# A change to a kernel

A Trainium2 kernel in Tile. Each change is traced through the code before it is run; then its result is given, and at the end why.

## The inputs

The reference program's inputs, by name, type and shape:

~~~text
L0_attn_x: float32 [2, 1024, 128]
L0_attn_ln_scale: float32 [128]
L0_attn_ln_bias: float32 [128]
L0_attn_wq: float32 [128, 128]
L0_attn_wk: float32 [128, 128]
L0_attn_wv: float32 [128, 128]
L0_ffn_gate_W: float32 [128, 8]
L0_ffn_W1: float32 [8, 128, 64]
L0_ffn_b1: float32 [8, 64]
L0_ffn_W2: float32 [8, 64, 128]
L0_ffn_b2: float32 [8, 128]
L0_ffn_Ws1: float32 [128, 64]
L0_ffn_bs1: float32 [64]
L0_ffn_Ws2: float32 [64, 128]
L0_ffn_bs2: float32 [128]
L0_ffn_route_scale: float32 []
L1_attn_Wq: float32 [128, 1024]
L1_attn_Wk: float32 [128, 512]
L1_attn_Wv: float32 [128, 512]
L1_attn_Wo: float32 [1024, 128]
L1_ffn_scale: float32 [128]
L1_ffn_gate_w: float32 [16, 128]
L1_ffn_gate_b: float32 [16]
L1_ffn_mlp1_w: float32 [16, 256, 128]
L1_ffn_mlp1_b: float32 [16, 256]
L1_ffn_mlp2_w: float32 [16, 128, 128]
L1_ffn_mlp2_b: float32 [16, 128]
~~~

## The kernel

This version passes the check below. Parts that the changes do not touch are left out, as marked.

~~~python
import math
from collections import Counter, defaultdict
from itertools import islice
from contextlib import ExitStack, contextmanager
import concourse.bass as bass
import concourse.tile as tile
from concourse import mybir
from concourse.masks import make_identity
F32 = mybir.dt.float32
F32R = mybir.dt.float32r
I32 = mybir.dt.int32
AF = mybir.ActivationFunctionType
ALU = mybir.AluOpType
AX = mybir.AxisListType
PE = mybir.EngineType.PE
PSUM = bass.MemoryType.PSUM
DRAM = bass.MemoryType.DRAM
D = 128
B = 2
T = 1024
NCHUNK = 4
CH = 512
TPC = 4
ORDER = """
# ... lines 25 to 28 left out
APART = (3, 7, 14, 15, 22, 23, 26, 27, 30, 31)
INV_SQRT_D = 1.0 / float(D) ** 0.5
def cols(t, w=128):
    return slice(t * w, (t + 1) * w)
def run(*gens):
    for g in gens:
        for _ in g:
            pass
class Side:
    def __init__(self, net=None):
        self.q = []
        self.net = net
    def add(self, gen):
        self.q.append(gen)
    def step(self, n=1):
        while n > 0 and self.q:
            with ExitStack() as ctx:
                if self.net is not None:
                    for ins in self.net.marks.values():
                        ctx.enter_context(self.net.tc.issue_after(ins.ins))
                if next(self.q[0], self) is self:
                    self.q.pop(0)
                else:
                    n -= 1
    def drain(self):
        while self.q:
            self.step()
class Net:
    def __init__(self, tc, aps):
        self.tc = tc
        self.nc = tc.nc
        self.a = aps
    def pool(self, ctx, name, bufs=1, space=None, side=None):
        kw = {} if space is None else {"space": space}
        if space is not DRAM:
            kw["reuse_waits"] = "tile"
        if side is not None:
            kw["side"] = side
        return ctx.enter_context(self.tc.tile_pool(name=name, bufs=bufs, **kw))
    def setup(self, ctx):
        nc = self.nc
        self.marks = {}
        self.fronts = set()
        self.nx = Counter()
        self.psu = None
        self.early = True
        self.const = self.pool(ctx, "const")
        self.small = self.pool(ctx, "small", 4)
        self.tok = self.pool(ctx, "tok", 2)
        self.hl = self.pool(ctx, "hl", 1)
        self.dram = self.pool(ctx, "dram", 2, DRAM)
        self.pst = self.pool(ctx, "pst", 3, PSUM)
        self.psy = self.pool(ctx, "psy", 1, PSUM)
        self.x = [self.const.tile([128, TPC, D], F32, name=f"x_{c}") for c in range(NCHUNK)]
        xin = self.a["x"].rearrange("(c t p) d -> c p t d", p=128, t=TPC)
        self.load_x = lambda c: nc.sync.dma_start(out=self.x[c], in_=xin[c])
        self.load_x(0)
        self.load_x(1)
        self.ident = self.const.tile([128, 128], F32, name="ident")
        make_identity(nc, self.ident)
        ones = self.tok.tile([128, CH], F32, tag="xT", name="ones")
        nc.vector.memset(ones, 1.0)
        self.zero = self.const.tile([128, 1], F32, name="zero")
        nc.vector.memset(self.zero, 0.0)
        self.ones_r = self.const.tile([128, 128], F32R, name="ones_r")
        nc.vector.tensor_copy(self.ones_r, ones[:, 0:128])
        self.ones = ones
    def pt(self, shape, name):
        return self.pst.tile(shape, F32, tag="t", name=name)
    def rsqrt(self, v, n, name):
        nc = self.nc
        y = self.small.tile([128, n], F32, tag="rsy", name=f"rs_{name}")
        w = self.small.tile([128, n], F32, tag="rsw", name=f"rw_{name}", bufs=1)
        nc.vector.tensor_single_scalar(w.bitcast(I32), v.bitcast(I32), 1, ALU.logical_shift_right)
        nc.vector.tensor_scalar(y.bitcast(I32), w.bitcast(I32), -1.0, float(0x5F3759DF), ALU.mult, ALU.add)
        for _ in range(3):
            nc.vector.tensor_mul(w, y, y)
            nc.vector.scalar_tensor_tensor(w, w, -0.5, v, ALU.mult, ALU.mult)
            nc.vector.scalar_tensor_tensor(y, w, 1.5, y, ALU.add, ALU.mult)
        return y
    def stats(self, srcs, name):
        nc = self.nc
        n = len(srcs)
        st = self.small.tile([128, n, nc.vector.BN_STATS_DIM], F32, tag="bnst", name=f"bs_{name}", bufs=1)
        mv = self.small.tile([128, n, 2], F32, tag="bnmv", name=f"mv_{name}", bufs=2)
        for i, src in enumerate(srcs):
            nc.vector.bn_stats(st[:, i, :], src)
            nc.vector.bn_aggr(mv[:, i, :], st[:, i, :])
            if i % 2 == 1:
                yield
        return mv
    def layer_norm(self, dsts, srcs, name, mul=1.0, eps=1e-5):
        nc = self.nc
        n = len(srcs)
        mv = yield from self.stats(srcs, name)
        v = self.small.tile([128, n], F32, tag="rsv", name=f"rv_{name}")
        nc.vector.tensor_scalar(v, mv[:, :, 1], mul, eps, ALU.mult, ALU.add)
        rs = self.rsqrt(v, n, name)
        yield
        for i in range(n):
            nc.vector.tensor_scalar(
                dsts[i], srcs[i], mv[:, i, 0:1], rs[:, i : i + 1], ALU.subtract, ALU.mult
            )
            if i % 2 == 1:
                yield
    def split(self, dst, src, lo=None):
        nc = self.nc
        k = nc.scalar.copy(dst[0], src)
        self.low_part = (lo or nc.vector).tensor_sub(dst[1], src, dst[0].bitcast(F32))
        return k
    def mm3(self, out, lhs, rhs, start=True, stop=True):
        for i, (l, r) in enumerate(((0, 0), (0, 1), (1, 0))):
            self.nc.tensor.matmul(out, lhsT=lhs[l], rhs=rhs[r], start=start and i == 0, stop=stop and i == 2)
    def transposes(self, dst, src):
        for t in range(TPC):
            self.nc.tensor.transpose(dst[:, cols(t)], src[:, t, :], self.ident)
    def attn0(self, ctx, cb, side_plan):
        nc, a = self.nc, self.a
        NG = 4
        wp = self.pool(ctx, "a0w")
        self.hot_r = wp.tile([128, CH], F32R, name="hot_r")
        nc.vector.tensor_copy(self.hot_r, self.ones)
        big = [self.pool(cb, "a0b0", side="right"), self.pool(ctx, "a0b1")]
        wk = self.pool(ctx, "a0wk", 2)
        ptp = self.pool(ctx, "a0pt", 8)
        ps_s = self.ps_s = self.pool(ctx, "a0s", 2, PSUM)
        def weight(name):
            return [wp.tile([128, 128], F32, name=name)] + [
                wp.tile([128, 128], F32R, name=f"{name}{i}") for i in range(2)
            ]
        wq, wk_, wq0, wk0 = (weight(x) for x in ("wq", "wk", "wq0s", "wk0s"))
        wv = wp.tile([128, 128], F32, name="wv")
        lnT = wp.tile([128, 2], F32, name="lnT")
        hm = wp.tile([128, 5], F32, name="hmask")
        mexp = [wp.tile([128, TPC, 128], F32R, name=f"mexp{i}") for i in range(2)]
        id_r = [wp.tile([128, 128], F32R, name=f"id_r{i}") for i in range(2)]
        lnsb = wp.tile([128, 2, D], F32, name="lnsb")
        ld = nc.sync.dma_start
        zero = self.zero
        ld(out=wq0[0], in_=a["a0wq0"])
        ld(out=wk0[0], in_=a["a0wk0"])
        ld(out=lnT, in_=a["a0lnT"])
        ld(out=hm, in_=a["hmask"])
        ld(out=wk_[0], in_=a["a0wk"])
        ld(out=wq[0], in_=a["a0wq"])
        ld(out=wv, in_=a["a0wv"])
        self.load_x(2)
        self.load_x(3)
        for w in (wq0, wk0):
            self.split(w[1:], w[0], nc.gpsimd)
        KS = [big[b].tile([128, NG, T], F32R, name=f"KS_{b}") for b in range(B)]
        V = [[big[b].tile([128, 4, 16, 32], F32, name=f"V_{b}_{i}") for i in range(2)] for b in range(B)]
        scratch = {}
        for k, c in [(0, 0), (1, 0), (1, 1), (0, 1), (1, 2), (1, 3), (0, 2), (0, 3)]:
            scratch[c, k] = self.dram.tile([NG, 4, 32, CH], F32, tag="a0d", name=f"{'qk'[k]}d_{c}", bufs=8)
        def ones_rows(cks):
            for c, k in cks:
                nc.sync.dma_start(out=scratch[c, k][:, :, 24:32, :], in_=self.hot_r.bitcast(F32))
            yield
        run(ones_rows(scratch))
# ... lines 189 to 192 left out
        def constants():
            with behind("lo"):
                for b in range(B):
                    for i in range(2):
                        nc.gpsimd.memset(V[b][i][:, :, :, 8:9], 1.0)
                nc.gpsimd.tensor_copy(id_r[0], self.ident)
                nc.gpsimd.tensor_scalar_mul(id_r[1], self.ident, hm[:, 4:5])
            for x in mexp:
                nc.scalar.copy(x.rearrange("p t r -> p (t r)"), zero.to_broadcast([128, CH]))
            yield
        xns, xTs = {}, {}
        after = {}
        def behind(name):
            return self.tc.issue_after(after[name].ins)
        def ln_stats(cs):
            n = TPC * len(cs)
            st = self.small.tile([128, n, nc.vector.BN_STATS_DIM], F32, tag="bnst", name=f"bs_a0_{cs[0]}", bufs=1)
            mv = self.small.tile([128, n, 2], F32, tag="bnmv", name=f"mv_a0_{cs[0]}", bufs=2)
            for i, c in enumerate(cs):
                for t in range(TPC):
                    k = i * TPC + t
                    nc.vector.bn_stats(st[:, k, :], self.x[c][:, t, :])
                    nc.vector.bn_aggr(mv[:, k, :], st[:, k, :])
                yield mv
        def ln_scale(cs, mv):
            n = TPC * len(cs)
            v = self.small.tile([128, n], F32, tag="rsv", name=f"rv_a0_{cs[0]}")
            nc.vector.tensor_scalar(v, mv[:, :, 1], 1.000001, 1e-11, ALU.mult, ALU.add)
            rs = self.rsqrt(v, n, f"a0_{cs[0]}")
            nm = self.small.tile([128, n], F32, tag="rsn", name=f"rn_a0_{cs[0]}", bufs=2)
            after["nm"] = nc.vector.scalar_tensor_tensor(nm, mv[:, :, 0], -1.0, rs, ALU.mult, ALU.mult)
            for i, c in enumerate(cs):
                lnp[c] = (mv, rs, nm, i * TPC)
        lnp = {}
        def prep_xn(c, act=range(TPC)):
            mv, rs, nm, k = lnp[c]
            xn = xns[c] = self.tok.tile([128, TPC, D], F32, tag="xn", name=f"xn0_{c}")
# ... lines 230 to 239 left out
        def prep_x0(c):
            tp = self.pt([128, CH], f"tp0_{c}")
            self.transposes(tp, xns[c])
            xT = self.tok.tile([128, CH], F32, tag="xT", name=f"xT0_{c}")
            xh = [self.hl.tile([128, CH], F32R, tag=f"fh{k}", name=f"xT{k}_{c}", bufs=3) for k in range(2)]
            self.marks["L"] = nc.scalar.activation(xh[0], tp, AF.Identity, bias=lnT[:, 1:2], scale=lnT[:, 0:1])
            nc.vector.tensor_scalar(xT, tp, lnT[:, 0:1], lnT[:, 1:2], ALU.mult, ALU.add)
            after["x"] = nc.vector.tensor_sub(xh[1], xT, xh[0].bitcast(F32))
            xTs[c] = (xT, xh)
            yield
        def prep_x(c, lo=None):
            tp = self.pt([128, CH], f"tp0_{c}")
            self.transposes(tp, xns[c])
            xT = self.tok.tile([128, CH], F32, tag="xT", name=f"xT0_{c}")
            self.marks["L"] = nc.scalar.activation(xT, tp, AF.Identity, bias=lnT[:, 1:2], scale=lnT[:, 0:1])
            yield
            xh = [self.hl.tile([128, CH], F32R, tag=f"fh{k}", name=f"xT{k}_{c}", bufs=3) for k in range(2)]
            self.marks["L"] = self.split(xh, xT, lo)
            after["lo"] = self.low_part
            xTs[c] = (xT, xh)
            yield
        def prep_q(c):
            p = self.pt([128, CH], f"pq_{c}")
            self.mm3(p, wq[1:], xTs[c][1])
            hl = [wk.tile([128, CH], F32R, tag=f"hl{k}", name=f"q{k}_{c}", bufs=4 - k) for k in range(2)]
            self.marks["L"] = self.split(hl, p)
            store(hl, (0, 0, 1), c, 0)
            if c == 0:
                loads.append((self.u0, lambda: qload(c)))
            yield
        def qload(c):
            if c > 0:
                QM[c] = wk.tile([128, NG, CH], F32R, tag="QM", name=f"QM_{c}")
            bands(QM[c], scratch[c, 0], 0 if c else 1)
        def banded(dst, w, c, k):
            p = self.pt([128, CH], f"pb{k}_{c}")
            for l, r in ((0, 0), (1, 0)):
                nc.tensor.matmul(p, lhsT=w[1 + l], rhs=xTs[c][1][r], start=l == 0, stop=False)
            return lambda: banded_low(p, dst, w, c, k)
        def banded_low(p, dst, w, c, k):
            nc.tensor.matmul(p, lhsT=w[1], rhs=xTs[c][1][1], start=False, stop=True)
            t = wk.tile([128, CH], F32R, tag="bt", name=f"bt{k}_{c}")
            self.marks["L"] = nc.scalar.activation(t, p, AF.Identity, bias=hm[:, 2 * k + 1 : 2 * k + 2], scale=hm[:, 2 * k : 2 * k + 1])
            after["b"] = nc.vector.tensor_sub(dst, p, t.bitcast(F32))
        def store(hl, order, c, k):
            d = scratch[c, k]
            for i, w in enumerate(order):
                self.marks["D"] = nc.sync.dma_start(out=d[:, :, 8 * i : 8 * i + 8, :], in_=hl[w].bitcast(F32))
            return d
        def bands(dst, d, g0):
            nc.sync.dma_start(out=dst[:, g0:].bitcast(F32), in_=d[g0:].rearrange("g j r t -> (j r) g t"))
        def prep_k(c):
            p = self.pt([128, CH], f"pk_{c}")
            self.mm3(p, wk_[1:], xTs[c][1])
            hl = [wk.tile([128, CH], F32R, tag=f"hl{k}", name=f"k{k}_{c}", bufs=4 - k) for k in range(2)]
            self.marks["L"] = self.split(hl, p)
            d = store(hl, (0, 1, 0), c, 1)
            (loads if c < 2 else late).append(
                (self.u0, lambda: bands(KS[c // 2][:, :, cols(c % 2, CH)], d, 1 if c < 2 else 0))
            )
            yield
        loads, late = [], []
        def prep_v(c):
            xT = xTs[c][0]
            p = self.pt([128, CH], f"pv_{c}")
            for t in range(TPC):
                nc.tensor.matmul(p[:, cols(t)], lhsT=xT[:, cols(t)], rhs=wv, start=True, stop=True)
            self.marks["L"] = nc.scalar.copy(
                V[c // 2][c % 2][:, :, :, 0:8], p.rearrange("p (t h d) -> p t h d", t=4, h=16)
            )
            yield
        def prep_res(c):
            xn = xns[c]
            with ExitStack() as ctx:
                ctx.enter_context(behind("lo"))
                nc.gpsimd.tensor_mul(xn, xn, lnsb[:, 0:1, :].to_broadcast([128, TPC, D]))
                nc.gpsimd.tensor_add(xn, xn, lnsb[:, 1:2, :].to_broadcast([128, TPC, D]))
                nc.gpsimd.tensor_add(self.x[c], self.x[c], xn)
            yield
        def prep_b(c, w, k, dst):
            banded(dst, w, c, k)()
            yield
        def weights0():
            with self.tc.issue_after(self.marks["D"].ins):
                self.ffn0_weights()
            yield
        QM = {}
        mxs = {}
        sts = []
        QX = {}
        def s_unit(n, t, h, pr):
            c, g = groups[n]
            if n not in mxs:
                mxs[n] = self.small.tile([128, 2, 4, TPC], F32, tag="mx", name=f"mx_{n}", bufs=3)
            ps = ps_s.tile([128, 2, CH], F32, tag="s", name=f"s_{n}_{t}_{h}_{pr}")
            for k in range(2):
                r = slice(32 * (2 * pr + k), 32 * (2 * pr + k) + 24)
                with ExitStack() as ctx:
                    if len(sts) > 5:
                        ctx.enter_context(self.tc.issue_after(sts[-5].ins))
                    self.last_s = nc.tensor.matmul(
                        ps[:, k, :], lhsT=QM[c][r, g, cols(t)], rhs=KS[c // 2][r, g, cols(h, CH)], start=True, stop=True
                    )
                if k == 0:
                    yield
            with behind("nm"):
                self.marks["V"] = nc.vector.tensor_reduce(
                    mxs[n][:, h, 2 * pr : 2 * pr + 2, t : t + 1], ps, AX.X, ALU.max, negate=True
                )
        def dense(ps, k):
            for _ in range(k):
                nc.tensor.matmul(ps, lhsT=self.ones_r, rhs=self.hot_r, start=True, stop=True)
        def s_finish(n):
            m = mxs.pop(n)
            x = mexp[n % 2]
            nc.vector.tensor_tensor(
                x.rearrange("p t (j r) -> p j t r", j=4)[:, :, :, 24], m[:, 0], m[:, 1], ALU.min
            )
            def row():
                c, g = groups[n]
                ps = self.pt([128, CH], f"qx_{n}")
                nc.tensor.matmul(ps, lhsT=id_r[1], rhs=QM[c][:, g, :], start=True, stop=False)
                for t in range(TPC):
                    nc.tensor.matmul(ps[:, cols(t)], lhsT=x[:, t, :], rhs=id_r[0], start=False, stop=t == 3)
                QX[n] = wk.tile([128, CH], F32R, tag="QX", name=f"QX_{n}", bufs=3)
                nc.scalar.copy(QX[n], ps)
            due[now[0] + 4].append(row)
        pairs = [None, None]
        sts.clear()
        def st_unit(n, kt, j, wide=False):
            c, g = groups[n]
            if j % 2 == 0:
                pairs[0] = ptp.tile([128, 2, CH], F32, tag="pt", name=f"pt_{n}_{kt}_{j}")
                pairs[1] = ps_s.tile([128, 2, CH], F32, tag="s", name=f"stw_{n}_{kt}_{j}") if wide else None
            e = pairs[0][:, j % 2, :]
            w = pairs[1]
            ps = self.pt([128, CH], f"st_{n}_{kt}_{j}") if w is None else w[:, j % 2, :]
            sts.append(
                nc.tensor.matmul(
                    ps, lhsT=KS[c // 2][32 * j : 32 * j + 25, g, cols(kt)], rhs=QX[n][32 * j : 32 * j + 25, :],
                    start=True, stop=True,
                )
            )
            if w is None:
                self.marks["A"] = nc.scalar.activation(e, ps, AF.Exp, scale=INV_SQRT_D)
            elif j % 2 == 1:
                self.marks["A"] = nc.scalar.activation(pairs[0], w, AF.Exp, scale=INV_SQRT_D)
            return e
        avs = {}
        def av_half(n, kt, i, es):
            c, g = groups[n]
            if (kt, i) == (0, 0):
                avs[n] = self.psy.tile([128, CH], F32, tag="y", name=f"av_{n}")
            q = cols(i, 256)
            def av(j):
                return nc.tensor.matmul(
                    avs[n][cols(j, 32), q], lhsT=V[c // 2][kt // 4][:, kt % 4, 4 * g + j, :], rhs=es[j][:, q],
                    start=kt == 0 and i == 0, stop=kt == 7 and i == 1, tile_position=(0, 32 * j),
                )
            if (kt, i) == (0, 0) and n % 4 == 0:
                dense(avs[n], BURST)
            first = av(3)
            with self.tc.issue_after(first.ins):
                for j in (2, 1, 0):
                    av(j)
        def av_finish(n):
            o = wk.tile([128, CH], F32, tag="avs", name=f"avs_{n}", bufs=1)
            nc.scalar.copy(o, avs.pop(n))
            due[now[0] + 5].append(lambda: av_add(n, o))
        def av_add(n, o):
            c, g = groups[n]
            tp = self.pt([128, CH], f"avt_{n}")
            for t in range(TPC):
                nc.tensor.transpose(tp[:, cols(t)], o[:, cols(t)], self.ident)
            tv = tp.rearrange("p (m e) -> p m e", e=32)
            rz = self.small.tile([128, 16], F32, tag="rz", name=f"rz_{n}")
            nc.vector.reciprocal(rz, tv[:, :, 8])
            ov = self.small.tile([128, 16, 8], F32, tag="ov", name=f"ov_{n}", bufs=1)
            nc.vector.tensor_mul(ov, tv[:, :, 0:8], rz.unsqueeze(2).to_broadcast([128, 16, 8]))
            self.nx[("a0", c)] += 1
            xs = self.x[c][:, :, cols(g, 32)]
            nc.gpsimd.tensor_add(xs, xs, ov.rearrange("p (t h) e -> p t (h e)", t=4))
        groups = [(c, g) for c in range(NCHUNK) for g in range(NG)]
        s_stream = [(n, t, h, pr) for n in range(16) for t in range(TPC) for h in range(2) for pr in range(2)]
        s_stream[:16] = [(0, t, h, pr) for h in range(2) for t in range(TPC) for pr in range(2)]
        t_stream = [(n, kt, j) for n in range(16) for kt in range(8) for j in range(4)]
        LEAD = 19
        BURST = 5
        AVLAG = 4
        hot = self.psy.tile([128, CH], F32, tag="y", name="hot")
        manual = self.tc.manual_schedule(engines={PE})
        manual.__enter__()
        dense(hot, 20)
        for mv in ln_stats((0,)):
            ln_scale((0,), mv)
# ... lines 435 to 442 left out
        with self.tc.issue_after(self.marks["L"].ins):
            for w in (wk_, wq):
                self.split(w[1:], w[0], nc.gpsimd)
        dense(hot, 4)
        QM[0] = wk.tile([128, NG, CH], F32R, tag="QM", name="QM_0")
        low = [
# ... lines 449 to 451 left out
        for f in low:
            f()
        dense(hot, 8)
        with behind("b"), self.tc.issue_after(self.marks["L"].ins):
            ln_scale((1, 2, 3), mv)
# ... lines 457 to 480 left out
        def warm(k):
            with self.tc.issue_after(self.last_s.ins):
                dense(hot, k)
        def s_gen():
            for n, t, h, pr in s_stream:
                yield from s_unit(n, t, h, pr)
                if (t, h, pr) == (3, 1, 1):
                    s_finish(n)
                yield
# ... lines 490 to 492 left out
        def tick():
            for f in due.pop(now[0], ()):
                f()
            now[0] += 1
        at = defaultdict(list)
# ... lines 498 to 500 left out
        with manual_end(manual):
            for u in range(2 * LEAD):
                next(sg)
                self.u0 = u
                if u % 2 == 1:
                    k, *gens = lead[u // 2]
                    for g in gens:
                        side.add(islice(g, 1))
                        side.drain()
                    warm(k)
                while loads and loads[0][0] + 3 <= u:
                    with self.tc.issue_after(self.marks["D"].ins):
                        loads.pop(0)[1]()
                tick()
            while loads:
                loads.pop(0)[1]()
            es = {}
            over = False
            plan = {24: weights0, **side_plan}
            u = 0
            while at or due:
                if u in (8, 136, 264):
                    qload(u // 128 + 1)
                if u in (40, 60):
                    late.pop(0)[1]()
                if u in plan:
                    side.add(plan[u]())
                if over:
                    if u % 2 == 0:
                        side.step(2 if u % 4 == 0 else 1)
                elif u % (4 if u < 160 else 10 if u < 300 else 6) == 2 and side.q:
                    side.step()
                if u == 160:
                    assert not side.q
                if u < 9 and u % 2 == 0:
                    warm(2)
                if u < len(t_stream):
                    es[t_stream[u]] = st_unit(*t_stream[u], over)
                over = next(sg, True) is True
                for n, kt, i in at.pop(u, ()):
                    av_half(n, kt, i, [es[n, kt, j] for j in range(4)])
                    if (kt, i) == (7, 1):
                        due[now[0] + 1].append(lambda n=n: av_finish(n))
                        if n == 7:
                            cb.close()
                tick()
                u += 1
            side.drain()
    def topk(self, sc, k, E, name):
        nc = self.nc
        n = sc.shape[1]
        idx = self.idx[:, 0:E].unsqueeze(1).to_broadcast([128, n, E])
        s1 = self.small.tile([128, n, 1], F32, tag="tk1", name=f"tk1_{name}")
        eq = self.small.tile([128, n, E], F32, tag="tk2", name=f"tk2_{name}", bufs=2)
        work = self.small.tile([128, n, E], F32, tag="tk3", name=f"tk3_{name}", bufs=2)
        sel = self.small.tile([128, n, E], F32, tag="tk4", name=f"tk4_{name}", bufs=2)
        first = self.small.tile([128, n, 1], F32, tag="tk5", name=f"tk5_{name}")
        for i in range(k):
            cur = sc if i == 0 else work
            m = first if i == 0 else s1
            nc.vector.tensor_reduce(m, cur, AX.X, ALU.max)
            nc.vector.tensor_tensor(eq, cur, m.to_broadcast([128, n, E]), ALU.is_equal)
            nc.vector.tensor_mul(eq, eq, idx)
            nc.vector.tensor_reduce(s1, eq, AX.X, ALU.max)
            nc.vector.tensor_tensor(eq, eq, s1.to_broadcast([128, n, E]), ALU.is_equal)
            if i + 1 < k:
                nc.vector.scalar_tensor_tensor(work, eq, -3.0e38, cur, ALU.mult, ALU.add)
            if i == 0:
                nc.vector.tensor_copy(sel, eq)
            else:
                nc.vector.tensor_add(sel, sel, eq)
            yield
        return sel, first
    def normalise(self, w, E, name):
        nc = self.nc
        n = w.shape[1]
        s = self.small.tile([128, n, 1], F32, tag="nrm", name=f"nrm_{name}")
        nc.vector.tensor_reduce(s, w[:, :, 0:E], AX.X, ALU.add)
        nc.vector.reciprocal(s, s)
        nc.vector.tensor_mul(w[:, :, 0:E], w[:, :, 0:E], s.to_broadcast([128, n, E]))
    def ffn0_weights(self):
        nc, a = self.nc, self.a
        wp = self.f0wp
        ld = nc.sync.dma_start
        self.f0gw = wp.tile([128, 8], F32, name="f0gw")
        self.f0w1 = [wp.tile([128, 576], F32, name="f0w1")] + [wp.tile([128, 576], F32R, name=f"f0w1{i}") for i in range(2)]
        self.f0b1 = wp.tile([128, 5], F32, name="f0b1")
        self.f0w2 = wp.tile([128, 5, 128], F32, name="f0w2")
        self.f0rs = wp.tile([128, 1], F32, name="f0rs")
        self.idx = self.const.tile([128, 16], F32, name="idx")
        ld(out=self.f0w1[0], in_=a["f0w1"])
        ld(out=self.f0gw, in_=a["f0gw"])
        ld(out=self.f0b1, in_=a["f0b1"])
        ld(out=self.f0w2, in_=a["f0w2"])
        ld(out=self.f0rs, in_=a["f0rs"].to_broadcast([128, 1]))
        ld(out=self.idx, in_=a["idx"].to_broadcast([128, 16]))
        self.split(self.f0w1[1:], self.f0w1[0], nc.gpsimd)
        self.f0st = {}
    def ffn0_front(self, *cs):
        nc = self.nc
        E = 8
        n = TPC * len(cs)
        name = f"f0_{cs[0]}"
        assert all(self.nx[("a0", c)] == 4 for c in cs)
        xls = [self.tok.tile([128, TPC, D], F32, tag="xn", name=f"f0xl_{c}") for c in cs]
        yield from self.layer_norm(
            [xl[:, t, :] for xl in xls for t in range(TPC)], [self.x[c][:, t, :] for c in cs for t in range(TPC)], name
        )
        def pt(shape, name):
            if self.psu is not None:
                return self.psu.tile(shape, F32, tag="v", name=name, bufs=1)
            return self.pt(shape, name)
        xTs, xhs = [], []
        for c, xl in zip(cs, xls):
            tp = pt([128, CH], f"f0tp_{c}")
            self.transposes(tp, xl)
            xT = self.tok.tile([128, CH], F32, tag="xT", name=f"f0T_{c}")
            nc.scalar.copy(xT, tp)
            xTs.append(xT)
            yield
        for c, xT in zip(cs, xTs):
            xh = [self.hl.tile([128, CH], F32R, tag=f"fh{k}", name=f"f0x{k}_{c}", bufs=3) for k in range(2)]
            self.split(xh, xT)
            xhs.append(xh)
            yield
        lg = pt([128, n, E], f"f0lg_{cs[0]}")
        for i, xT in enumerate(xTs):
            for t in range(TPC):
                nc.tensor.matmul(lg[:, TPC * i + t, :], lhsT=xT[:, cols(t)], rhs=self.f0gw, start=True, stop=True)
        sc = self.small.tile([128, n, E], F32, tag="f0sc", name=f"sc_{name}", bufs=2)
        nc.scalar.activation(sc, lg, AF.Exp, scale=-1.0)
        yield
        nc.vector.tensor_scalar(sc, sc, 1.0, None, ALU.add)
        nc.vector.reciprocal(sc, sc)
        nc.vector.tensor_scalar(sc, sc, self.f0rs, None, ALU.mult)
        yield
        sel, _ = yield from self.topk(sc, 2, E, name)
        g = self.small.tile([128, n, E + 1], F32, tag="f0g", name=f"g_{name}", bufs=2)
        nc.vector.memset(g[:, :, E : E + 1], 1.0)
        nc.vector.tensor_mul(g[:, :, 0:E], sc, sel)
        self.normalise(g, E, name)
        yield
        for i, c in enumerate(cs):
            gp = pt([E + 1, CH], f"f0gp_{c}")
            self.transposes(gp, g[:, TPC * i : TPC * i + TPC, :])
            gT = self.hl.tile([128, CH], F32, tag="fgT", name=f"f0gT_{c}", bufs=3)
            nc.scalar.copy(gT[64 : 65 + E], gp)
            gd = self.dram.tile([E, CH], F32, tag="f0gd", name=f"f0gd_{c}", bufs=4)
            nc.sync.dma_start(out=gd, in_=gT[64 : 64 + E])
            self.f0st[c] = (xhs[i], gT, gd)
            yield
    def ffn0_up(self, c):
        nc, wk = self.nc, self.f0k
        xh, gT, gd = self.f0st[c]
        gb = [wk.tile([128, CH], F32, tag="f0gb", name=f"f0gb_{c}_{f}", bufs=4) for f in range(4)]
        for e in range(8):
            nc.sync.dma_start(
                out=gb[e // 2][cols(e % 2, 64), :], in_=gd[e : e + 1, :].to_broadcast([64, CH])
            )
        hs = []
        for f in (4, 0, 1, 2, 3):
            m = 128 if f < 4 else 64
            if self.psu is None:
                p = self.pt([128, CH], f"f0p_{c}_{f}")
            else:
                p = self.psu.tile([128, CH], F32, tag="u", name=f"f0p_{c}_{f}", bufs=3)
            self.mm3(p[:m], [w[:, 128 * f : 128 * f + m] for w in self.f0w1[1:]], xh)
            h = gT if f == 4 else wk.tile([128, CH], F32, tag="f0h", name=f"f0h_{c}_{f}", bufs=6)
# ... lines 669 to 671 left out
            hs.append((h, m if f < 4 else 73, f))
            if self.early:
                yield
        self.f0st[c] = hs
        yield
    def ffn0_down(self, c):
        nc = self.nc
        hs = self.f0st.pop(c)
        whole = self.early
        if whole:
            y = self.psy.tile([128, TPC, D], F32, tag="y", name=f"f0y_{c}")
        for t in range(TPC):
            yt = y[:, t, :] if whole else self.pt([128, D], f"f0y_{c}_{t}")
            for h, m, f in hs:
                nc.tensor.matmul(yt, lhsT=h[:m, cols(t)], rhs=self.f0w2[:m, f, :], start=f == 4, stop=f == 3)
            if not whole:
                xt = self.x[c][:, t, :]
                nc.vector.tensor_add(xt, xt, yt)
# ... lines 690 to 695 left out
    def attn1_weights(self, ctx):
# ... lines 697 to 699 left out
        self.cos = wp.tile([128, T], F32, name="cos")
        self.sin = wp.tile([128, T], F32, name="sin")
        self.cmask = wp.tile([128, CH], F32, name="cmask")
        self.bmask = wp.tile([4, 4, 1], F32, name="bmask")
        self.a1wq = [wp.tile([128, 1024], F32R, name=f"a1wq{i}") for i in range(2)]
        self.a1wk = [wp.tile([128, 512], F32R, name=f"a1wk{i}") for i in range(2)]
        self.a1wvo = [wp.tile([128, 4, 256], F32R, name=f"a1wvo{i}") for i in range(2)]
        for ws, nm, i in ((self.a1wk, "a1wk", 0), (self.a1wq, "a1wq", 0), (self.a1wq, "a1wq", 1)):
            raw = self.tok.tile([128, CH], F32, tag="xT", name=f"r_{nm}{i}")
# ... lines 709 to 712 left out
        for kv in range(4):
            raw = self.tok.tile([128, CH], F32, tag="xT", name=f"r_wvo{kv}")
# ... lines 715 to 717 left out
            p = self.pt([128, 256], f"wvo_{kv}")
            nc.tensor.matmul(p, lhsT=raw[:, 0:128], rhs=raw[:, 128:384], start=True, stop=True)
            self.split([w[:, kv, :] for w in self.a1wvo], p)
            yield
# ... lines 722 to 726 left out
    def attn1_pools(self, ctx):
        self.a1x = self.pool(ctx, "a1x", 1, side="right")
        self.a1p = self.pool(ctx, "a1p", 2, side="right")
        self.a1r = self.pool(ctx, "a1r", 2, side="right")
        self.a1k = self.pool(ctx, "a1wkp", 2, side="right")
        rp = self.pool(ctx, "a1rows", side="right")
        self.rows = [rp.tile([128, 4, 128], F32R, name=f"rows_{i}") for i in range(3)]
        self.four_r = rp.tile([128, 128], F32R, name="four_r")
        for r in self.rows:
            self.nc.gpsimd.memset(r.bitcast(F32), 0.0)
        self.nc.gpsimd.memset(self.four_r.bitcast(F32), 0.0)
        self.nc.gpsimd.tensor_copy(self.four_r[0:4], self.ones_r[0:4].bitcast(F32))
    def attn1_x(self, b):
        return [self.a1x.tile([128, 2, CH], F32R, tag=f"a1xT{k}", name=f"a1xT{k}_{b}") for k in range(2)]
    def attn1_front(self, b, xh, i):
# ... lines 742 to 744 left out
        xl = self.tok.tile([128, TPC, D], F32, tag="xn", name=f"a1xl_{c}")
        yield from self.layer_norm(
            [xl[:, t, :] for t in range(TPC)], [self.x[c][:, t, :] for t in range(TPC)], f"a1_{c}"
        )
        tp = self.pt([128, CH], f"a1tp_{c}")
        self.transposes(tp, xl)
        self.split([w[:, i, :] for w in xh], tp)
        self.fronts.add((b, i))
        yield
    def rope(self, dst, p, i, name):
        nc, wk = self.nc, self.a1r
        cs = cols(i, CH)
        A = wk.tile([128, CH], F32, tag="rA", name=f"rA_{name}", bufs=2)
        Bt = wk.tile([128, CH], F32, tag="rB", name=f"rB_{name}")
        nc.vector.tensor_mul(A, p, self.cos[:, cs])
        nc.vector.tensor_mul(Bt[0:64], p[64:128], self.sin[64:128, cs])
        nc.vector.tensor_mul(Bt[64:128], p[0:64], self.sin[0:64, cs])
        nc.gpsimd.tensor_add(A, A, Bt)
        nc.scalar.copy(dst[0], A)
        nc.gpsimd.tensor_sub(dst[1], A, dst[0].bitcast(F32))
    def attn1_proj(self, b, kv, xh):
        nc, pp = self.nc, self.a1p
        K = [pp.tile([128, T], F32R, tag=f"K{k}", name=f"K{k}_{b}_{kv}") for k in range(2)]
        Q = [pp.tile([128, 2, T], F32R, tag=f"Q{k}", name=f"Q{k}_{b}_{kv}") for k in range(2)]
        V = pp.tile([128, 8, 2, 129], F32, tag="V", name=f"V_{b}_{kv}")
# ... lines 770 to 794 left out
    def rows_apart(self, b, kv, qc):
        return 16 * b + 4 * kv + qc in APART
    def attn1_s(self, kvt, b, kv, qc, res):
        nc, wk = self.nc, self.a1k
        K, Q, V = kvt
        m = self.small.tile([128, 4], F32, tag="a1m", name=f"m_{b}_{kv}_{qc}")
        for t in range(2):
            qt = 2 * qc + t
            n = (qt + 1) * 128
            for h in range(2):
                col = m[:, 2 * h + t : 2 * h + t + 1]
                ini = -3.0e38
                for k0 in range(0, n, CH):
                    k1 = min(n, k0 + CH)
                    s = self.a1s.tile([128, CH], F32, tag="s", name=f"s_{b}_{kv}_{h}_{qt}_{k0}")
                    with ExitStack() as ctx:
                        if len(self.sts1) > 4:
                            ctx.enter_context(self.tc.issue_after(self.sts1[-4].ins))
                        nc.tensor.matmul(
                            s[:, 0 : k1 - k0], lhsT=Q[0][:, h, cols(qt)], rhs=K[0][:, k0:k1], start=True, stop=True
                        )
                    if k1 < n:
                        ini = self.small.tile([128, 1], F32, tag="pm", name=f"pm_{b}_{kv}_{h}_{qt}_{k0}")
# ... lines 818 to 823 left out
                    yield
        tp = self.pt([4, 128], f"mt_{b}_{kv}_{qc}")
        nc.tensor.transpose(tp, m, self.ident)
        if self.rows_apart(b, kv, qc):
            mb = wk.tile([128, 4, 128], F32, tag="mb", name=f"mb_{b}_{kv}_{qc}")
            nc.scalar.copy(mb[0:4, 0, :], tp)
            md = self.dram.tile([4, 128], F32, tag="a1md", name=f"md_{b}_{kv}_{qc}", bufs=4)
            nc.sync.dma_start(out=md, in_=mb[0:4, 0, :])
# ... lines 832 to 834 left out
            return
        r = self.rows[self.nx["rows"] % len(self.rows)]
        self.nx["rows"] += 1
        nc.vector.tensor_mul(r[0:4], self.bmask.to_broadcast([4, 4, 128]), tp.unsqueeze(1).to_broadcast([4, 4, 128]))
        res[(b, kv, qc)] = r
        yield
    def attn1_st(self, kvt, b, kv, qc, kt, mr):
        nc, wk = self.nc, self.a1k
        K, Q, V = kvt
        last = kt == 2 * qc + 1
        w = 128 if last else 256
        q0 = 2 * qc * 128 + 256 - w
        p = self.pt([128, 2, 256], f"st_{b}_{kv}_{qc}_{kt}")
        o = p[:, :, 256 - w :]
        apart = self.rows_apart(b, kv, qc)
        for i, (l, r) in enumerate(((0, 0), (0, 1), (1, 0))):
            k = nc.tensor.matmul(
                o, lhsT=K[l][:, cols(kt)], rhs=Q[r][:, :, q0 : q0 + w], start=i == 0, stop=apart and i == 2
            )
        self.sts1.append(k)
        self.marks["E"] = k
        mv = mr.rearrange("p (h t) q -> p h (t q)", h=2)[:, :, 256 - w :]
        if not apart:
            nc.tensor.matmul(o, lhsT=self.four_r, rhs=mv, start=False, stop=True)
        e = wk.tile([128, 2, 256], F32, tag="pt", name=f"pt_{b}_{kv}_{qc}_{kt}", bufs=4)
        if apart:
# ... lines 861 to 863 left out
        self.marks["A"] = k
        if kt >= 2 * qc:
            d = e[:, :, cols(kt - 2 * qc)]
            nc.gpsimd.affine_select(d, d, [[0, 2], [1, 128]], ALU.is_ge, 0.0, base=0, channel_multiplier=-1)
        return e
    def attn1_av(self, kvt, b, kv, qc, kt, e, acc):
        nc = self.nc
        V = kvt[2]
        for t in range(2):
            qt = 2 * qc + t
            if kt > qt:
                continue
            if kt == 0:
                if t == 0:
                    o = self.a1o.tile([128, CH], F32, tag="o", name=f"o_{b}_{kv}_{qt}")
                else:
                    o = self.psy.tile([128, CH], F32, tag="y", name=f"o_{b}_{kv}_{qt}")
                acc[t] = o[:, 0:258].rearrange("p (h d) -> p h d", h=2)
            for h in range(2):
                nc.tensor.matmul(
                    acc[t][:, h, :], lhsT=e[:, h, cols(t)], rhs=V[:, kt, h, :],
                    start=(kt == 0 and h == 0), stop=(kt == qt and h == 1),
                )
            if kt == qt:
                self.nx[("a1", 2 * b + qt // 4)] += 1
                rz = self.small.tile([128, 2, 1], F32, tag="a1rz", name=f"rz_{b}_{kv}_{qt}")
                nc.vector.reciprocal(rz, acc[t][:, :, 128:129])
                xt = self.x[2 * b + qt // 4][:, qt % 4, :]
                w = self.a1k.tile([128, 2, 128], F32, tag="fin", name=f"w_{b}_{kv}_{qt}", bufs=1)
# ... lines 893 to 896 left out
    def attn1(self, first, first_gen, xh, side_plan):
# ... lines 898 to 918 left out
        def s_stream():
            for b, kv, qc in units:
                need = 5 if qc < 2 else 10
                while pdone.get((b, kv), 0) < need:
                    next(ps)
                yield from self.attn1_s(kvts[(b, kv)], b, kv, qc, mres)
        ps = proj_stream()
        next(ps)
        ss = s_stream()
        lead = 0
        lag = []
        step = 0
        for u, (b, kv, qc) in enumerate(units):
            for g in side_plan.get(u, ()):
                extra.add(g())
            kvt = kvts[(b, kv)]
            while (b, kv, qc) not in mres:
                next(ss)
                lead += 1
            mr = mres.pop((b, kv, qc))
            acc = {}
            for kt in range(2 * qc + 2):
                e = self.attn1_st(kvt, b, kv, qc, kt, mr)
                step += 1
                while lead < 13 + step * 28 // 20:
# ... lines 944 to 947 left out
                while sum(pdone.values()) - 5 < want:
                    if next(ps, 1) == 1:
                        break
                extra.step()
                lag.append((kvt, b, kv, qc, kt, e, acc))
                if len(lag) > 1:
                    self.attn1_av(*lag.pop(0))
        for args in lag:
            self.attn1_av(*args)
        extra.drain()
    def ffn1_weights(self):
        nc, a = self.nc, self.a
        wp = self.f1wp
        E = 16
        ld = nc.sync.dma_start
        self.f1w1 = [wp.tile([128, E, 128], F32R, name=f"f1w1{i}") for i in range(2)]
        self.f1w2 = [wp.tile([128, E, 128], F32R, name=f"f1w2{i}") for i in range(2)]
        self.f1gw = wp.tile([128, E], F32, name="f1gw")
        self.f1gb = wp.tile([128, E], F32, name="f1gb")
        self.f1b1 = wp.tile([128, E], F32, name="f1b1")
        self.f1b2 = wp.tile([E, 128], F32, name="f1b2")
        self.f1sc = wp.tile([128, 1], F32, name="f1sc")
# ... lines 970 to 974 left out
        for nm, ws in (("f1w1", self.f1w1), ("f1w2", self.f1w2)):
            for q in range(4):
                raw = self.tok.tile([128, CH], F32, tag="xT", name=f"{nm}r{q}").rearrange("p (e i) -> p e i", e=4)
# ... lines 978 to 987 left out
    def ffn1_front(self, c):
        nc = self.nc
        E = 16
# ... lines 991 to 993 left out
        v = self.small.tile([128, 2 * TPC], F32, tag="f1v", name=f"f1v_{c}")
# ... lines 995 to 998 left out
        xl = self.tok.tile([128, TPC, D], F32, tag="xl", name=f"f1xl_{c}")
        tt = self.tok.tile([128, TPC, D], F32, tag="xn", name=f"f1tt_{c}")
# ... lines 1001 to 1006 left out
        nc.gpsimd.tensor_add(x, x, xl)
        tp = self.pt([128, CH], f"f1tp_{c}")
        self.transposes(tp, tt)
        xT = self.tok.tile([128, CH], F32, tag="xT", name=f"f1T_{c}")
        nc.scalar.mul(xT, tp, self.f1sc)
        yield
        xh = [self.hl.tile([128, CH], F32R, tag=f"fh{k}", name=f"f1x{k}_{c}", bufs=3) for k in range(2)]
# ... lines 1014 to 1016 left out
        for t in range(TPC):
            nc.tensor.matmul(lg[:, t, :], lhsT=xT[:, cols(t)], rhs=self.f1gw, start=True, stop=True)
        g = self.small.tile([128, TPC, E], F32, tag="f1g", name=f"f1g_{c}", bufs=2)
        nc.vector.tensor_add(g, lg, self.f1gb.unsqueeze(1).to_broadcast([128, TPC, E]))
# ... lines 1021 to 1026 left out
        for _ in range(6 if c < 2 else 1):
# ... lines 1028 to 1033 left out
        gT = self.hl.tile([E, CH], F32, tag="fgT", name=f"f1gT_{c}", bufs=3)
        nc.scalar.copy(gT, gp)
        gd = self.dram.tile([E, CH], F32, tag="f1gd", name=f"f1gd_{c}", bufs=4)
# ... lines 1037 to 1039 left out
    def ffn1_back(self, c, wk, pu, out):
        nc = self.nc
        E = 16
        LAG = 7
# ... lines 1044 to 1046 left out
        def bcast(e):
            gb = wk.tile([128, CH], F32, tag="f1gb", name=f"f1gb_{c}_{e}", bufs=8)
            nc.sync.dma_start(out=gb, in_=gd[e : e + 1, :].to_broadcast([128, CH]))
            gbs.append(gb)
        for e in range(4):
            bcast(e)
        y = self.psy.tile([128, CH], F32, tag="y", name=f"f1y_{c}")
        nc.tensor.matmul(y, lhsT=self.f1b2, rhs=gT, start=True, stop=False)
        hs = []
        for e in range(E + LAG):
            if e + 4 < E:
                bcast(e + 4)
            if e < E:
                p = pu.tile([128, CH], F32, tag="u", name=f"f1p_{c}_{e}")
                self.mm3(p, [w[:, e, :] for w in self.f1w1], xh)
                f = wk.tile([128, CH], F32, tag="f", name=f"f1f_{c}_{e}", bufs=5)
# ... lines 1063 to 1066 left out
            if 0 <= d < E:
                fs = [wk.tile([128, CH], F32R, tag=f"fs{k}", name=f"f1s{k}_{c}_{d}", bufs=8) for k in range(2)]
                self.split(fs, hs[d], nc.gpsimd if d % 5 in (1, 3) and d < (E if c < 3 else 10) else nc.vector)
                hs[d] = fs
            d = e - LAG
# ... lines 1072 to 1074 left out
        yT = wk.tile([128, CH], F32, tag="f1yT", name=f"f1yT_{c}")
        nc.scalar.copy(yT, y)
        yield
        tp = self.pt([128, TPC, D], f"f1ytp_{c}")
        for t in range(TPC):
            nc.tensor.transpose(tp[:, t, :], yT[:, cols(t)], self.ident)
        res = self.tok.tile([128, TPC, D], F32, tag="xl", name=f"res_{c}")
        nc.vector.tensor_add(res, self.x[c], tp)
        nc.sync.dma_start(out=out[c], in_=res)
        yield
@contextmanager
def manual_end(manual):
    try:
        yield
    finally:
        manual.__exit__(None, None, None)
def interleave(main, *sides, ratio=1):
    s = Side()
    for g in sides:
        s.add(g)
    for _ in main:
        s.step(ratio)
    s.drain()
def held(net, gen):
    while True:
        with ExitStack() as ctx:
            for ins in net.marks.values():
                ctx.enter_context(net.tc.issue_after(ins.ins))
            if next(gen, gen) is gen:
                return
        yield
def later(gen, n):
    for _ in range(n):
        yield
    yield from gen
def build(tc, aps, upto=4):
    n = Net(tc, aps)
    out = aps["out"].rearrange("(c t p) d -> c p t d", p=128, t=TPC)
    def dump():
        for c in range(NCHUNK):
            tc.nc.sync.dma_start(out=out[c], in_=n.x[c])
    with ExitStack() as ctx:
# ... lines 1117 to 1141 left out
        with ExitStack() as c0:
# ... lines 1143 to 1149 left out
            n.psu = None
            n.early = False
        with ExitStack() as c2:
            with ExitStack() as c3:
                n.a1s = n.pool(c3, "a1s", 3, PSUM)
                n.a1o = n.pool(c3, "a1o", 1, PSUM)
                def front1():
                    xh[1] = n.attn1_x(1)
                    yield from n.attn1_front(1, xh[1], 0)
                    yield from n.attn1_front(1, xh[1], 1)
                def weights1():
                    cr.close()
                    n.f1wp = n.pool(c2, "f1w")
                    yield from n.ffn1_weights()
# ... lines 1164 to 1225 left out
def kernel(**inputs):
# ... lines 1227 to 1232 left out
    for k, v in arrays.items():
        aps[k] = nc.dram_tensor(f"in_{k}", v.shape, mybir.dt.from_np(v.dtype), kind="ExternalInput").ap()
    aps["out"] = nc.dram_tensor("out_0", (B * T, D), F32, kind="ExternalOutput").ap()
    with tile.TileContext(nc, schedule_with_timeline_sim=True) as tc:
        build(tc, aps)
    r = run_bass_kernel_spmd(nc, [{f"in_{k}": v for k, v in arrays.items()}], core_ids=[0])
    return np.asarray(r.results[0]["out_0"]).reshape(B, T, D)
~~~

## The check

Each version is built for the chip and then run in the instruction-level simulator with its race detector on. The run must end, and the outputs must be finite and agree with the reference within bounds. A version can fail by a data race, a semaphore race, a deadlock, NaN or inf, wrong values, a read of memory that it has not written, or a refusal by the build. The simulator fills memory that was never written with NaN and refuses most reads of bytes that still belong to an earlier tile. Tile gives a tile its slot at its first write; tiles of one tag take their slots in the order in which the code first writes them, while other ready work may be reordered; a deadlock over slots is found when the kernel is built.

## Change 1, to the kernel above

~~~diff
--- before.py
+++ after.py
@@ -72,6 +72,7 @@
         self.nx = Counter()
         self.psu = None
         self.early = True
+        self.owed = 0
         self.const = self.pool(ctx, "const")
         self.small = self.pool(ctx, "small", 4)
         self.tok = self.pool(ctx, "tok", 2)
@@ -142,8 +143,12 @@
     def transposes(self, dst, src):
         for t in range(TPC):
             self.nc.tensor.transpose(dst[:, cols(t)], src[:, t, :], self.ident)
+    def dense(self, ps, k):
+        for _ in range(k):
+            self.nc.tensor.matmul(ps, lhsT=self.ones_r, rhs=self.hot_r, start=True, stop=True)
     def attn0(self, ctx, cb, side_plan):
         nc, a = self.nc, self.a
+        dense = self.dense
         NG = 4
         wp = self.pool(ctx, "a0w")
         self.hot_r = wp.tile([128, CH], F32R, name="hot_r")
@@ -346,9 +351,6 @@
                 self.marks["V"] = nc.vector.tensor_reduce(
                     mxs[n][:, h, 2 * pr : 2 * pr + 2, t : t + 1], ps, AX.X, ALU.max, negate=True
                 )
-        def dense(ps, k):
-            for _ in range(k):
-                nc.tensor.matmul(ps, lhsT=self.ones_r, rhs=self.hot_r, start=True, stop=True)
         def s_finish(n):
             m = mxs.pop(n)
             x = mexp[n % 2]
@@ -371,6 +373,9 @@
             if j % 2 == 0:
                 pairs[0] = ptp.tile([128, 2, CH], F32, tag="pt", name=f"pt_{n}_{kt}_{j}")
                 pairs[1] = ps_s.tile([128, 2, CH], F32, tag="s", name=f"stw_{n}_{kt}_{j}") if wide else None
+                if wide and self.owed:
+                    dense(pairs[1][:, 0, :], self.owed)
+                    self.owed = 0
             e = pairs[0][:, j % 2, :]
             w = pairs[1]
             ps = self.pt([128, CH], f"st_{n}_{kt}_{j}") if w is None else w[:, j % 2, :]
@@ -388,15 +393,13 @@
         avs = {}
         def av_half(n, kt, i, es):
             c, g = groups[n]
-            if (kt, i) == (0, 0):
-                avs[n] = self.psy.tile([128, CH], F32, tag="y", name=f"av_{n}")
             q = cols(i, 256)
             def av(j):
                 return nc.tensor.matmul(
                     avs[n][cols(j, 32), q], lhsT=V[c // 2][kt // 4][:, kt % 4, 4 * g + j, :], rhs=es[j][:, q],
                     start=kt == 0 and i == 0, stop=kt == 7 and i == 1, tile_position=(0, 32 * j),
                 )
-            if (kt, i) == (0, 0) and n % 4 == 0:
+            if (kt, i) == (0, 0) and n % 8 == 0:
                 dense(avs[n], BURST)
             first = av(3)
             with self.tc.issue_after(first.ins):
@@ -537,6 +540,9 @@
                 if u < len(t_stream):
                     es[t_stream[u]] = st_unit(*t_stream[u], over)
                 over = next(sg, True) is True
+                if u % 32 == 7 and u < len(t_stream):
+                    avs[u // 32] = self.psy.tile([128, CH], F32, tag="y", name=f"av_{u // 32}")
+                    dense(avs[u // 32], 1)
                 for n, kt, i in at.pop(u, ()):
                     av_half(n, kt, i, [es[n, kt, j] for j in range(4)])
                     if (kt, i) == (7, 1):
@@ -613,6 +619,8 @@
         xTs, xhs = [], []
         for c, xl in zip(cs, xls):
             tp = pt([128, CH], f"f0tp_{c}")
+            if self.early and c in (0, 2):
+                self.dense(tp, 4)
             self.transposes(tp, xl)
             xT = self.tok.tile([128, CH], F32, tag="xT", name=f"f0T_{c}")
             nc.scalar.copy(xT, tp)
@@ -627,6 +635,7 @@
         for i, xT in enumerate(xTs):
             for t in range(TPC):
                 nc.tensor.matmul(lg[:, TPC * i + t, :], lhsT=xT[:, cols(t)], rhs=self.f0gw, start=True, stop=True)
+        self.owed = 2
         sc = self.small.tile([128, n, E], F32, tag="f0sc", name=f"sc_{name}", bufs=2)
         nc.scalar.activation(sc, lg, AF.Exp, scale=-1.0)
         yield
~~~

### Trace

1. The hunks in order.
 - `setup` adds the Python counter `self.owed = 0`.
 - `dense` becomes a method using `self.ones_r` (pool "const") and `self.hot_r` (pool "a0w"); `attn0` binds `dense = self.dense` and the local function goes.
 - `st_unit` may put `self.owed` dense matmuls into bank 0 of a wide tile of `ps_s`, tag "s".
 - `av_half` no longer creates `avs[n]`, and its burst runs for n % 8 == 0.
 - The main loop creates `avs[u // 32]` in `psy`, tag "y", at u % 32 == 7 and writes it with one dense matmul.
 - `ffn0_front` puts 4 dense matmuls into `tp` for c 0 and 2, and sets `self.owed = 2` after the logits.

2. Names and operands of `dense`. `self.ones_r` is written in `setup` by `tensor_copy(self.ones_r, ones[:, 0:128])`; `self.hot_r` is written at the head of `attn0`. Both are F32R, 128 partitions; the output is 512 fp32, exactly one 2 KiB bank, the most that the Trainium skill allows one matmul. The method computes what the local function did, so the move alone alters nothing.

3. The `owed` matmuls. `dense(pairs[1][:, 0, :], self.owed)` runs just after `pairs[1]` is created under `wide`, so it makes that tile's first write, where the j-even `st` matmul did before. That `st` matmul has `start=True` and M=128, all four quadrants, so it overwrites all 512 columns. Both are TensorE instructions, and the Trainium skill's PSUM page says that PSUM writes land in issue order. With `owed` at 0 nothing is emitted. Bank 1 is written only by j odd, and the exp reads both banks after that. No stale value survives.

4. The front's dense matmuls. `tp` is [128, CH], one bank; the four transposes then overwrite all its columns before `nc.scalar.copy(xT, tp)`. The open question is whether `self.hot_r` is still alive: it sits in "a0w", entered on `attn0`'s `ctx`. Which fronts run as sides of `attn0` is decided in `build`, whose lines are left out. Nothing printed settles it, so it does not enter the verdict.

5. The accumulation bits under the new dense matmul in `avs[n]`. Does a full-bank `start=True` write spoil the av group? For (kt, i) == (0, 0) each `av(j)` has `start=True` and writes 32 partitions, its own quadrant. It clears that quadrant's bits over the bank, so columns 256 to 511 at i=1 overwrite as well. The dense result is thrown away, burst or not. Values stay right once the matmuls run.

6. Now the slot. `self.psy = self.pool(ctx, "psy", 1, PSUM)`: one buffer, tag "y". Its tiles in `attn0`, in order of creation, are `hot = self.psy.tile([128, CH], F32, tag="y", name="hot")`, then av_0, av_1 and on to av_15. A tile of tag "y" gets the slot at its first write, once the tile before it is released, and that release depends on every access to the earlier tile. So the last write to `hot` has to come before the first write to av_0.

7. Who writes `hot`? `dense(hot, 20)`, `dense(hot, 4)` and `dense(hot, 8)` in the preparation; `warm(k)` in the lead loop; and in the main loop `if u < 9 and u % 2 == 0: warm(2)`. `warm` does `dense(hot, k)` under `issue_after(self.last_s.ins)`. The main loop restarts with `u = 0`, so these warms fall at u = 0, 2, 4, 6 and 8.

8. First trips by hand.
 - u = 0 to 6: `u % 32 == 7` is false; warms at 0, 2, 4, 6 write `hot`, the slot's holder.
 - u = 7: no warm (odd). `st_unit(0, 1, 3)` is traced, then `avs[0] = self.psy.tile(...)` and `dense(avs[0], 1)`: av_0's first write.
 - u = 8: `warm(2)` is traced, two more writes to `hot`.
 
 The write that asks for the slot at u=7 therefore precedes, in code order, two writes to the tile that must give it up.

9. Could the warms at u=8 be issued ahead of the dense matmul at u=7? Both are TensorE instructions, inside `manual = self.tc.manual_schedule(engines={PE})`, entered after `hot` is created and left through `manual_end(manual)` around both loops. PE thus keeps the order of the code. `issue_after(self.last_s.ins)` only pushes the warms behind an earlier s matmul; it cannot pull them forward. Hence `dense(avs[0], 1)` waits for `hot`'s release, the release waits for the u=8 warms, and these wait behind `dense(avs[0], 1)` on PE. That is a cycle.

10. Why did the former code not have it? av_0 was created in `av_half` at (0, 0), called from `at.pop(u, ())`, on a trip that the filling of `at` decides. The lines filling `at` are left out, but the new code's order at u = 7 and 8 is fully printed. A rebinding of `hot` in the omitted lines is not suggested by any printed one.

11. The middle and last trips. At u = 39, `avs[1]` wants the slot from av_0, whose last matmuls and `av_finish` copy depend on the left-out `at`. If those matmuls are traced by u = 38, the copy on ScalarE can proceed without PE and there is no cycle. The last creation is at u = 487, n = 15, below `len(t_stream)` = 512, so all sixteen tiles are created. Only n = 0 has printed evidence against it.

12. Weighing. The `owed` write and the accumulation bits close on the `start=True` that follows them; `hot_r`'s lifetime in the front remains unseen and only possible. The cycle of step 9 holds on every schedule, since PE's order is fixed, and it is met first. The forecast is a deadlock over the single "y" slot between `hot` and av_0, which the build would find.

Verdict before the run: it deadlocks (chance of passing: 4 in 100).

### Result

The version deadlocked.

~~~text
DeadlockException: Deadlock detected!
Tile QM_2_1749 (needed by I-1750, InstDMACopy from kernel.py::295) is waiting for a slot of tag 'QM' of pool 'a0wk' (bufs=2); all of that tag's slots are held by QM_0_275, QM_1_676.
Tile r_a1wq1_3200 (needed by I-3201, InstDMACopy from kernel.py::718) is waiting for a slot of tag 'xT' of pool 'tok' (bufs=2); all of that tag's slots are held by r_a1wk0_2898, r_a1wq0_3066.
Tile av_0_674 (needed by I-675, InstMatmult from kernel.py::148) is waiting for a slot of tag 'y' of pool 'psy' (bufs=1); all of that tag's slots are held by hot_175.
If the tiles on a line above must be live at the same time, raise bufs= for their tag or give some of them another tag.
  line 1245, in kernel: with tile.TileContext(nc, schedule_with_timeline_sim=True) as tc:
~~~

## Trying a fix

Steps 8 and 9 found it: av_0_674, needed by I-675, waits for the one "y" slot held by hot_175. The repair must put every write to hot before trip 7; ending the warms at u = 6 does so and keeps the new early dense matmul.

~~~diff
--- before.py
+++ after.py
@@ -536,5 +536,5 @@
                 if u == 160:
                     assert not side.q
-                if u < 9 and u % 2 == 0:
+                if u < 7 and u % 2 == 0:
                     warm(2)
                 if u < len(t_stream):
~~~

The last write to hot now falls in trip 6, ahead of av_0's first write in PE order, so the slot can be released; the QM and xT waits are likely consequences. No tile or space is added. Two risks rest on left-out lines: at u = 39 the last av_0 matmuls must already be traced, and hot_r must still be alive in the front for c = 2. Passing seems more likely than not. Chance of passing: 72 in 100.

The patched version passed the check.

The run confirms that ending the warms at u = 6 cures the fault for the check; the patched version was not run on a chip. It gives up the two warm matmuls of u = 8 and none of the change. "must put every write to hot before trip 7" is too strong: moving the first write to av_0 behind the warms of u = 8 would also remove this cycle. With that one line changed the waits on QM and xT went as well, so they were consequences. The forecast's two risks did not show.

## Why change 1 failed

A slot is given at the first write of the new tile and freed after the last access to the old one; `manual_schedule(engines={PE})` fixes the order of those accesses on PE. The earlier kernel created av_0 in `av_half`, driven by `at`. The lines that fill `at` are left out, but since that kernel passed, the first write of av_0 must have come after the last warm.

On a chip. The build stops while the instructions are being ordered, so no program exists and nothing reaches a chip.

The trace in hindsight. Steps 7 to 9 decided it, and they hold: the last writers of `hot` at u = 8, the first write of av_0 at u = 7, and the fixed PE order. The recount agrees: five warms from u = 0 to 8, `t_stream[7]` equal to (0, 1, 3), and a last creation at u = 487 with n = 15.

Steps 4, 10 and 11 rested partly on left-out lines (`build` and the filling of `at`). The patched version keeps all sixteen creations, the `owed` matmuls and the front's dense matmuls, and it passed. For the check, that settles the doubts on av_1 and on the life of `hot_r`.

To carry over. When a tile's first write is moved earlier on an engine whose order is fixed, list every later access, read or write, to the tile whose slot it needs, including loop accesses guarded by small trip counts. With one buffer that is the tile before it in the tag. One such access that must come after the new write, by that engine's order or through a wait on work behind it, closes a cycle.
